# A change to a kernel

A Trainium2 kernel in Tile for eight cores. Each change is traced through the code before it is run; then its result is given, and at the end why.

## The inputs

From the reference program:

~~~python
kernel_name = 'mk_macaron_d1_jaxref_r8_a850a0'
_drawn_inputs = setup_float32
def setup_float32(seed: int=0):
    np.random.seed(seed)
    _w = jnp.asarray
    def _L0_attn_setup():
        import jax, jax.numpy as jnp
        import numpy as np
        D_MODEL = 128
        NUM_HEADS = 16
        HEAD_DIM = D_MODEL // NUM_HEADS
        ALPHA = 1.0
        key = jax.random.key(0)
        ks = jax.random.split(key, 9)
        B, T, D = (2, 256, D_MODEL)
        s = 1.0 / np.sqrt(D)
        inp = {'x': jax.random.normal(ks[0], (B, T, D), dtype=jnp.float32), 'Wq': jax.random.uniform(ks[1], (D, D), jnp.float32, -s, s), 'bq': jax.random.uniform(ks[2], (D,), jnp.float32, -s, s), 'Wk': jax.random.uniform(ks[3], (D, D), jnp.float32, -s, s), 'bk': jax.random.uniform(ks[4], (D,), jnp.float32, -s, s), 'Wv': jax.random.uniform(ks[5], (D, D), jnp.float32, -s, s), 'bv': jax.random.uniform(ks[6], (D,), jnp.float32, -s, s), 'Wo': jax.random.uniform(ks[7], (D, D), jnp.float32, -s, s), 'bo': jax.random.uniform(ks[8], (D,), jnp.float32, -s, s)}
        return inp
    _L0_attn_in = _L0_attn_setup()
    def _L0_ffn_setup():
        import jax, jax.numpy as jnp
        import numpy as np
        B, T, D, E, K = (2, 256, 128, 8, 2)
        H = 2 * D
        key = jax.random.key(0)
        ks = jax.random.split(key, 5)
        s = 0.02
        return {'x': jax.random.normal(ks[0], (B, T, D), jnp.float32), 'Wr': jax.random.normal(ks[1], (D, E), jnp.float32) * s, 'br': jnp.zeros((E,), jnp.float32), 'W1': jax.random.normal(ks[2], (E, D, H), jnp.float32) * s, 'b1': jnp.zeros((E, H), jnp.float32), 'W2': jax.random.normal(ks[3], (E, H, D), jnp.float32) * s, 'b2': jnp.zeros((E, D), jnp.float32)}
    _L0_ffn_in = _L0_ffn_setup()
    _d = {'L0_attn_x': _L0_attn_in['x'], 'L0_attn_Wq': _L0_attn_in['Wq'], 'L0_attn_bq': _L0_attn_in['bq'], 'L0_attn_Wk': _L0_attn_in['Wk'], 'L0_attn_bk': _L0_attn_in['bk'], 'L0_attn_Wv': _L0_attn_in['Wv'], 'L0_attn_bv': _L0_attn_in['bv'], 'L0_attn_Wo': _L0_attn_in['Wo'], 'L0_attn_bo': _L0_attn_in['bo'], 'L0_ffn_Wr': _L0_ffn_in['Wr'], 'L0_ffn_br': _L0_ffn_in['br'], 'L0_ffn_W1': _L0_ffn_in['W1'], 'L0_ffn_b1': _L0_ffn_in['b1'], 'L0_ffn_W2': _L0_ffn_in['W2'], 'L0_ffn_b2': _L0_ffn_in['b2']}
    _x0 = _d['L0_attn_x']
    _d['L0_attn_x'] = jax.random.normal(jax.random.fold_in(jax.random.key(0), 1), (32, 256, 128), dtype=_x0.dtype)
    del _x0
    return _d
def setup_float32(seed=0):
    import zlib
    import numpy as np
    out = dict(_drawn_inputs(seed))
    spreads = {'L0_ffn_br': (0.0, 0.1), 'L0_ffn_b1': (0.0, 0.555), 'L0_ffn_b2': (0.0, 0.1)}
    factors = {'L0_attn_bq': 8.0, 'L0_attn_bk': 8.0}
    for name, (base, spread) in spreads.items():
        noise = np.random.default_rng([zlib.crc32(name.encode()), seed]).standard_normal(out[name].shape)
        drawn = base * np.exp(spread * noise) if base else spread * noise
        out[name] = jnp.asarray(drawn.astype(out[name].dtype))
    for name, factor in factors.items():
        out[name] = (out[name] * factor).astype(out[name].dtype)
    return out
def setup_inputs():
    return {k: jnp.asarray(v).astype(jnp.bfloat16) for k, v in setup_float32(0).items()}
~~~

## The kernel

This version passes the check below.

~~~python
import numpy as np
import ml_dtypes
import concourse.bass as bass
from concourse import mybir
F32 = mybir.dt.float32
BF = mybir.dt.bfloat16
ACTF = mybir.ActivationFunctionType
ALU = mybir.AluOpType
NB = 4
E = 8
H = 16
PAD = 2.0 ** 127
GROUPS = [list(range(8))]
ACT_EXPERTS = (4, 5, 6, 7)
DVE_EXPERTS = (0, 1, 2, 3)
BY_PE = ((1, 0), (1, 1), (2, 2), (2, 3))
def input_shard_spec():
    return {"L0_attn_x": (("core_a", "core_b", "hbm"), None, None)}
def _consts():
    i = np.arange(256)
    q = np.zeros((32, 256), np.float32)
    k = np.zeros((32, 256), np.float32)
    q[16], k[16] = -i, 1.0
    q[17], k[17] = 1.0, i
    for r, blk in enumerate([1, 2, 3, 4, 5, 6, 7, 9, 10, 11, 12, 13, 14, 15]):
        q[18 + r] = np.where(i // 16 < blk, -30000.0, 0.0)
        k[18 + r] = np.where(i // 16 == blk, 1.0, 0.0)
    ident = np.eye(128, dtype=np.float32)
    return np.concatenate([ident, np.tile(q, (4, 1)), np.tile(k, (4, 1))], axis=1).astype(ml_dtypes.bfloat16)
def _expert_rows():
    return np.repeat(np.eye(E, dtype=np.float32), 128, axis=1).astype(ml_dtypes.bfloat16)
class Bank:
    def __init__(self, tc):
        self.tc = tc
        self.first = None
    def mm(self, out, lhsT, rhs):
        nc = self.tc.nc
        first = self.first is None
        ins = nc.tensor.matmul(out, lhsT, rhs, start=first, stop=True, skip_group_check=True)
        if first:
            self.first = ins
        else:
            self.tc.add_manual_dep(
                ins.ins, self.first.ins.name,
                mybir.DependencyInfo(mybir.DependencyClass.NoSync, mybir.DependencyReason.DATA),
                reason="bank clear first")
        return ins
def run(*gens):
    live = [[0.0, k, g, w] for k, (g, w) in enumerate(gens)]
    while live:
        live.sort(key=lambda r: (r[0], r[1]))
        r = live[0]
        try:
            next(r[2])
            r[0] += r[3]
        except StopIteration:
            live.remove(r)
def kernel(tc, ins, outs):
    nc = tc.nc
    out = outs[0]
    x_in = ins["L0_attn_x"]
    ET = mybir.EngineType
    import contextlib
    with contextlib.ExitStack() as st:
        cpool = st.enter_context(tc.sbuf_pool(name="const", bufs=1))
        wpool = st.enter_context(tc.sbuf_pool(name="work", bufs=2))
        ps = st.enter_context(tc.psum_pool(name="ps", bufs=1))
        tags = {}
        def small(shape, dt, name):
            tags[name] = tags.get(name, 0) + 1
            return wpool.tile(shape, dt, name=name, tag=f"{name}_{tags[name]}", bufs=1)
        def ring(shape, dt, name, bufs):
            return wpool.tile(shape, dt, name=name, tag=name, bufs=bufs)
        def bank(shape, dt, name, tag):
            return ps.tile(shape, dt, name=name, tag=tag, bufs={"a": 1, "w": 2, "S": 4, "acc": 1}[tag])
        xb = cpool.tile([128, NB, 2, 128], BF, name="xb")
        xv = x_in.rearrange("b (p t) d -> p b t d", t=2)
        cst_d = nc.inline_tensor(_consts(), name="csts")
        cst = cpool.tile([128, 640], BF, name="cst")
        ident = cst[:, 0:128]
        posq = cst[:, 128:384]
        posk = cst[:, 384:640]
        erow_d = nc.inline_tensor(_expert_rows(), name="erows")
        erow = cpool.tile([E, E * 128], BF, name="erow")
        Wr = ins["L0_ffn_Wr"]
        wr_raw = cpool.tile([128, E], BF, name="wr_raw")
        wr_b = cpool.tile([128, E], BF, name="wr_b")
        wrf = cpool.tile([128, E], F32, name="wrf")
        wr_hi = cpool.tile([128, E], BF, name="wr_hi")
        wr_lo = cpool.tile([128, E], BF, name="wr_lo")
        W1 = ins["L0_ffn_W1"]
        w1_raw = cpool.tile([128, E, 256], BF, name="w1_raw")
        w1_b = cpool.tile([128, E, 256], BF, name="w1_b")
        w1 = cpool.tile([128, E, 256], BF, name="w1")
        w2 = cpool.tile([128, E, 2, 128], BF, name="w2")
        b2 = cpool.tile([E, 128], BF, name="b2")
        wn = cpool.tile([128, 4, 128], BF, name="wn")
        bn = cpool.tile([128, 3], BF, name="bn")
        bo = cpool.tile([1, 128], BF, name="bo")
        blk = st.enter_context(tc.block(name="body", schedule_with_timeline_sim=True))
        nc.sync.dma_start(out=xb[:], in_=xv)
        nc.scalar.dma_start(out=cst[:, 0:128], in_=cst_d[:, 0:128])
        nc.gpsimd.dma_start(out=wr_b[0:127], in_=Wr[127:128, :].partition_broadcast(127))
        nc.scalar.dma_start(out=wr_raw[0:127], in_=Wr[0:127, :])
        nc.sync.dma_start(out=w1_raw[0:127], in_=W1[:, 0:127, :].rearrange("e d h -> d e h"))
        nc.gpsimd.dma_start(out=wr_hi[127:128], in_=ins["L0_ffn_br"][None, :])
        nc.scalar.dma_start(out=w1_b[0:127], in_=W1[:, 127, :].partition_broadcast(127))
        nc.sync.dma_start(out=erow[:], in_=erow_d[:, :])
        nc.sync.dma_start(out=w1[127:128], in_=ins["L0_ffn_b1"][None, :, :])
        for k, nm in enumerate("qkvo"):
            (nc.gpsimd if k < 2 else nc.sync).dma_start(out=wn[:, k], in_=ins["L0_attn_W" + nm][:, :])
        for k, nm in enumerate("qkv"):
            nc.sync.dma_start(out=bn[:, k:k + 1], in_=ins["L0_attn_b" + nm][:, None])
        nc.sync.dma_start(out=w2[:], in_=ins["L0_ffn_W2"].rearrange("e (k p) d -> p e k d", p=128))
        nc.sync.dma_start(out=b2[:], in_=ins["L0_ffn_b2"][:, :])
        nc.sync.dma_start(out=bo[:], in_=ins["L0_attn_bo"][None, :])
        nc.sync.dma_start(out=cst[:, 128:640], in_=cst_d[:, 128:640])
        ones1 = cpool.tile([1, 128], BF, name="ones1")
        eps = cpool.tile([128, 1], F32, name="eps")
        nc.vector.memset(eps[:], 1e-5)
        nc.vector.memset(ones1[:], 1.0)
        nc.vector.memset(wr_lo[:], 0.0)
        nc.scalar.preload_act_table_set("natural_log_exp_and_others")
        xh_all = cpool.tile([128, 12, 2, 128], BF, name="xh_all")
        nc.vector.memset(xh_all[:, :, :, 127:128], 1.0)
        lg_all = cpool.tile([128, 16, 14], F32, name="lg_all")
        nc.vector.memset(lg_all[:], PAD)
        v_all = cpool.tile([128, NB, 2, H, 9], BF, name="v_all")
        wq = cpool.tile([128, 4, 128], BF, name="wq")
        wk = cpool.tile([128, 2, 128], BF, name="wk")
        wv = cpool.tile([128, 128], BF, name="wv")
        wo = cpool.tile([128, 128], BF, name="wo")
        nc.gpsimd.memset(wq[:], 0.0)
        nc.gpsimd.memset(wk[:], 0.0)
        for b in range(NB):
            nc.gpsimd.memset(v_all[:, b, :, :, 8:9], 1.0)
        routed = {}
        cnt = {"xh": 0, "m": 0}
        def router_weights():
            nc.vector.tensor_tensor(wrf[0:127], wr_raw[0:127], wr_b[0:127], ALU.subtract)
            nc.vector.tensor_copy(wr_hi[0:127], wrf[0:127])
            nc.vector.tensor_tensor(wr_lo[0:127], wrf[0:127], wr_hi[0:127], ALU.subtract)
        def attn_weights():
            weff = cpool.tile([128, 3, 128], BF, name="weff")
            c127 = cpool.tile([128, 3], F32, name="c127")
            nc.vector.tensor_copy(c127[:], wn[:, 0:3, 127])
            for k in range(3):
                nc.gpsimd.tensor_scalar(weff[:, k, 0:127], wn[:, k, 0:127], c127[:, k:k + 1], None, ALU.subtract)
            nc.vector.tensor_copy(weff[:, :, 127], bn[:])
            yield
            pt = bank([128, 4, 128], BF, "pt_w", "S")
            for k in range(3):
                nc.tensor.transpose(pt[:, k], weff[:, k], ident)
            nc.tensor.transpose(pt[:, 3], wn[:, 3], ident)
            src = pt.rearrange("p k (g m d) -> p k g m d", g=4, m=4)
            wq5 = wq.rearrange("p v (g m d) -> p v g m d", g=4, m=4)
            wk5 = wk.rearrange("p v (g m d) -> p v g m d", g=4, m=4)
            for mp in range(4):
                nc.vector.tensor_copy(wq5[:, mp, :, mp % 2], src[:, 0, :, mp])
            for s in range(2):
                nc.vector.tensor_copy(wk5[:, s, :, 0:2], src[:, 1, :, 2 * s:2 * s + 2])
            nc.scalar.copy(wv[:], pt[:, 2])
            nc.scalar.copy(wo[:], pt[:, 3])
            yield
        def layernorm(x, nm, nb=1, fast=False, tag="a"):
            stt = small([128, nb, 2, 6], F32, f"bnst{nb}")
            mv = small([128, nb, 2, 2], F32, f"mv{nb}")
            for b in range(nb):
                for t in range(2):
                    nc.vector.bn_stats(stt[:, b, t], x[:, b, t])
                for t in range(2):
                    nc.vector.bn_aggr(mv[:, b, t], stt[:, b, t])
            rs = small([128, nb, 2], F32, f"rs{nb}")
            nc.scalar.activation(rs[:], mv[:, :, :, 1], ACTF.Ln, bias=eps[:], scale=1.0)
            nc.scalar.activation(rs[:], rs[:], ACTF.Exp, scale=-0.5)
            nm_ = small([128, nb, 1], F32, f"nmr{nb}")
            nc.vector.scalar_tensor_tensor(nm_[:], mv[:, :, 0, 0:1], -1.0, rs[:, :, 0:1], ALU.mult, ALU.mult)
            xTs = []
            for b in range(nb):
                xh = xh_all[:, cnt["xh"]]
                cnt["xh"] += 1
                if nm == "a" or fast:
                    nc.scalar.activation(xh[:, 0, 0:127], x[:, b, 0, 0:127], ACTF.Identity, bias=nm_[:, b], scale=rs[:, b, 0:1])
                else:
                    nc.gpsimd.tensor_scalar(xh[:, 0, 0:127], x[:, b, 0, 0:127], rs[:, b, 0:1], nm_[:, b], ALU.mult, ALU.add)
                (nc.gpsimd if nb > 1 and not fast else nc.vector).tensor_scalar(xh[:, 1, 0:127], x[:, b, 1, 0:127], mv[:, b, 1, 0:1], rs[:, b, 1:2], ALU.subtract, ALU.mult)
                pt = bank([128, 2, 128], BF, "pt_x", tag)
                for t in (1, 0):
                    nc.tensor.transpose(pt[:, t], xh[:, t], ident)
                xT = small([128, 256], BF, "xT")
                if fast and b:
                    nc.scalar.copy(xT[:], pt.rearrange("p t d -> p (t d)"))
                elif nm == "a":
                    nc.vector.tensor_copy(xT.rearrange("p (d t) -> p t d", t=2), pt[:])
                else:
                    nc.vector.tensor_copy(xT[:], pt.rearrange("p t d -> p (t d)"))
                xTs.append(xT)
            return xTs
        def router(xTs, tag):
            nb = len(xTs)
            n = 2 * nb
            lp = bank([128, n, E], F32, "lp", tag)
            bk = Bank(tc)
            for b, xT in enumerate(xTs):
                for t in range(2):
                    bk.mm(lp[:, 2 * b + t], xT[:, bass.ts(t, 128)], wr_hi[:])
                    bk.mm(lp[:, 2 * b + t], xT[:, bass.ts(t, 128)], wr_lo[:])
            lg = lg_all[:, 2 * cnt["m"]:2 * cnt["m"] + n]
            cnt["m"] += nb
            nc.vector.tensor_copy(lg[:, :, 0:E], lp[:])
            m8 = small([128, n, 8], F32, f"m8{nb}")
            rep = small([128, n, 14], F32, f"rep{nb}")
            for t in range(n):
                nc.vector.max(m8[:, t], lg[:, t, 0:E])
            d = small([128, n, E], F32, f"dl{nb}")
            nc.vector.tensor_tensor(d[:], lg[:, :, 0:E], m8[:, :, 0:1].to_broadcast([128, n, E]), ALU.subtract)
            ex = small([128, n, E], F32, f"ex{nb}")
            nc.scalar.activation(ex[:], d[:], ACTF.Exp)
            nc.vector.memset(m8[:, :, 2:8], PAD)
            for t in range(n):
                nc.vector.match_replace(rep[:, t], m8[:, t], lg[:, t], -PAD)
            em = small([128, n, E], F32, f"em{nb}")
            nc.vector.scalar_tensor_tensor(em[:], rep[:, :, 0:E], -PAD, ex[:], ALU.is_equal, ALU.mult)
            sm = small([128, n], F32, f"sm{nb}")
            nc.vector.reduce_sum(sm[:], em[:], axis=mybir.AxisListType.X)
            rc = small([128, n], F32, f"rc{nb}")
            nc.vector.reciprocal(rc[:], sm[:])
            gt = small([128, n, E], BF, f"gt{nb}")
            nc.vector.scalar_tensor_tensor(gt[:], em[:], 0.5, rc[:].unsqueeze(2).to_broadcast([128, n, E]), ALU.mult, ALU.mult)
            gp = bank([E, n, 128], BF, "gp", tag)
            for t in range(n):
                nc.tensor.transpose(gp[:, t], gt[:, t], ident)
            gT = small([E, n * 128], BF, f"gT{nb}")
            if nb > 1 and tag == "S":
                nc.scalar.copy(gT[:], gp.rearrange("e t p -> e (t p)"))
            else:
                nc.vector.tensor_copy(gT[:], gp.rearrange("e t p -> e (t p)"))
            return gT
        def spread_dma(gT, nb):
            gd = nc.dram_tensor(f"gd{cnt['m']}", [E, 256 * nb], BF)
            nc.sync.dma_start(out=gd[:, :], in_=gT[:])
            Gs = []
            for b in range(nb):
                G = small([128, E, 256], BF, "G")
                nc.sync.dma_start(out=G[:], in_=gd[:, bass.ts(b, 256)].partition_broadcast(128))
                Gs.append(G)
            return Gs
        def route(keys, x, fast=False, tag="a"):
            nb = len(keys)
            xTs = layernorm(x, "f", nb, fast, tag)
            yield
            if fast:
                router_weights()
            gT = router(xTs, tag)
            Gs = [None] * nb if keys[0] in BY_PE else spread_dma(gT, nb)
            for b, key in enumerate(keys):
                routed[key] = (xTs[b], gT[:, bass.ts(b, 256)], Gs[b])
            yield
        n_act = len(ACT_EXPERTS)
        e0 = ACT_EXPERTS[0]
        def ffn(key, x, xo):
            xT, gT, G = routed.pop(key)
            gx = small([128, n_act, 256], BF, "gx")
            if G is None:
                G = small([128, 4, 256], BF, "Gpe")
                for e in (0, 4, 2, 6):
                    gp = bank([128, 2, 256], F32, "gb", "w")
                    for k in range(2):
                        nc.tensor.matmul(gp[:, k], erow[:, bass.ts(e + k, 128)], gT, start=True, stop=True)
                    if e < 4:
                        nc.scalar.copy(G[:, e:e + 2], gp[:])
                    else:
                        nc.vector.tensor_tensor(gx[:, e - e0:e - e0 + 2], gp[:], xT[:].unsqueeze(1).to_broadcast([128, 2, 256]), ALU.mult)
            else:
                nc.vector.tensor_tensor(gx[:, 0:2], G[:, e0:e0 + 2], xT[:].unsqueeze(1).to_broadcast([128, 2, 256]), ALU.mult)
                for k in range(2, n_act):
                    nc.gpsimd.tensor_tensor(gx[:, k], G[:, e0 + k], xT[:], ALU.mult)
            yield
            acc = bank([128, 2, 128], F32, "acc", "acc")
            bk = Bank(tc)
            for t in range(2):
                bk.mm(acc[:, t], gT[:, bass.ts(t, 128)], b2[:])
            order = (0, 4, 1, 5, 2, 6, 3, 7)
            pend = []
            def second(e, hd):
                for k in range(2):
                    for t in range(2):
                        bk.mm(acc[:, t], hd[:, k, bass.ts(t, 128)], w2[:, e, k])
            for e in order:
                hp = bank([128, 2, 256], F32, "hp", "w")
                on_act = e in ACT_EXPERTS
                rhs = gx[:, e - e0] if on_act else xT[:]
                for k in range(2):
                    nc.tensor.matmul(hp[:, k], w1[:, e, bass.ts(k, 128)], rhs, start=True, stop=True)
                hd = ring([128, 2, 256], BF, "hd", 10)
                if on_act:
                    nc.scalar.activation(hd[:], hp[:], ACTF.Relu)
                else:
                    nc.vector.scalar_tensor_tensor(hd[:], hp[:], 0.0, G[:, e].unsqueeze(1).to_broadcast([128, 2, 256]), ALU.max, ALU.mult)
                pend.append((e, hd))
                if len(pend) > 2:
                    second(*pend.pop(0))
                yield
            for p in pend:
                second(*p)
            nc.vector.tensor_tensor(xo, acc[:], x, ALU.add)
            yield
        qkv = {}
        def attn_pre(b, x):
            (xT,) = layernorm(x, "a", tag="S")
            yield
            q = small([128, 4, 256], BF, "q")
            kk = small([128, 2, 256], BF, "kk")
            for s in range(2):
                qp = bank([128, 2, 256], F32, "qp", "S")
                for k in range(2):
                    nc.tensor.matmul(qp[:, k], wq[:, 2 * s + k], xT[:], start=True, stop=True)
                nc.vector.scalar_tensor_tensor(q[:, 2 * s:2 * s + 2], qp[:], 0.35355339059327373, posq.unsqueeze(1).to_broadcast([128, 2, 256]), ALU.mult, ALU.add)
                yield
                if s == 0:
                    kp = bank([128, 2, 256], F32, "kp", "S")
                    for k in range(2):
                        nc.tensor.matmul(kp[:, k], wk[:, k], xT[:], start=True, stop=True)
                    nc.vector.tensor_tensor(kk[:], kp[:], posk.unsqueeze(1).to_broadcast([128, 2, 256]), ALU.add)
                    yield
            vp = bank([128, 2, 128], F32, "vp", "S")
            va = v_all[:, b]
            for t in range(2):
                nc.tensor.matmul(vp[:, t], xT[:, bass.ts(t, 128)], wv[:], start=True, stop=True)
            nc.scalar.copy(va[:, :, :, 0:8], vp.rearrange("p t (h d) -> p t h d", d=8))
            qkv[b] = (q, kk, va)
            yield
        pvs = {}
        def attn_sm(b):
            q, kk, va = qkv[b]
            p0s = {}
            p1s = {}
            for s in range(2):
                for g2 in (0, 2):
                    sps = [bank([128, 2, 256], F32, "sp", "S") for _ in range(2)]
                    for m in range(2):
                        for k, sp in enumerate(sps):
                            gs = slice(32 * (g2 + k), 32 * (g2 + k) + 32)
                            nc.tensor.matmul(sp[:, m], kk[gs, s, 0:128], q[gs, 2 * s + m], start=True, stop=True)
                    for k, sp in enumerate(sps):
                        p0 = ring([128, 2, 256], BF, "p0", 16)
                        nc.scalar.activation(p0[:], sp[:], ACTF.Exp)
                        nc.gpsimd.affine_select(p0[:, :, 0:128], p0[:, :, 0:128], [[0, 2], [1, 128]], ALU.is_ge, 0.0, base=0, channel_multiplier=-1)
                        p0s[(s, g2 + k)] = p0
                        yield
            for g2 in (0, 2):
                sps = [bank([128, 4, 128], F32, "sp1", "S") for _ in range(2)]
                for mp in range(4):
                    for k, sp in enumerate(sps):
                        gs = slice(32 * (g2 + k), 32 * (g2 + k) + 32)
                        nc.tensor.matmul(sp[:, mp], kk[gs, mp // 2, 128:256], q[gs, mp, 128:256], start=True, stop=True)
                for k, sp in enumerate(sps):
                    p1 = ring([128, 4, 128], BF, "p1", 8)
                    nc.scalar.activation(p1[:], sp[:], ACTF.Exp)
                    nc.gpsimd.affine_select(p1[:], p1[:], [[0, 4], [1, 128]], ALU.is_ge, 0.0, base=0, channel_multiplier=-1)
                    p1s[g2 + k] = p1
                    yield
            qkv[b] = (p0s, p1s, va)
        def attn_pv(b, tag):
            p0s, p1s, va = qkv.pop(b)
            pv = bank([128, 2, H, 9], F32, "pv", tag)
            pvs[b] = pv
            bk = Bank(tc)
            for s in range(2):
                for g in range(4):
                    for m in range(2):
                        h = 4 * g + 2 * s + m
                        for t in range(2):
                            bk.mm(pv[:, t, h], p0s[(s, g)][:, m, bass.ts(t, 128)], va[:, 0, h])
            for g in range(4):
                for mp in range(4):
                    h = 4 * g + mp
                    bk.mm(pv[:, 1, h], p1s[g][:, mp], va[:, 1, h])
            yield
        def attn_post(b, x, xo, tag):
            pv = pvs.pop(b)
            rc = small([128, 2, H], F32, "rcd")
            nc.vector.reciprocal(rc[:], pv[:, :, :, 8])
            o = small([128, 2, 128], BF, "o")
            for t in range(2):
                nc.vector.tensor_tensor(o[:, t].rearrange("p (h d) -> p h d", d=8), pv[:, t, :, 0:8], rc[:, t].unsqueeze(2).to_broadcast([128, H, 8]), ALU.mult)
            yield
            op = bank([128, 2, 128], BF, "op", tag)
            for t in range(2):
                nc.tensor.transpose(op[:, t], o[:, t], ident)
            oT = small([128, 256], BF, "oT")
            nc.vector.tensor_copy(oT.rearrange("p (t d) -> p t d", t=2), op.rearrange("p b (d t) -> p t b d", t=2))
            yp = bank([128, 2, 128], F32, "yp", tag)
            bk2 = Bank(tc)
            for t in range(2):
                bk2.mm(yp[:, t], oT[:, bass.ts(t, 128)], wo[:])
                bk2.mm(yp[:, t], ones1[:], bo[:])
            nc.vector.tensor_tensor(xo, yp[:], x, ALU.add)
            yield
        x1 = cpool.tile([128, NB, 2, 128], F32, name="x1")
        x2 = cpool.tile([128, NB, 2, 128], F32, name="x2")
        x3 = [cpool.tile([128, 256], BF, name=f"x3_{b}") for b in range(NB)]
        every = [cpool.tile([128, 8, 256], BF, name=f"ev{b}") for b in range(NB)]
        ov = out.rearrange("(r b) (p t) d -> b p r (t d)", r=8, t=2)
        def R1(b):
            return route([(1, k) for k in b], xb[:, b[0]:b[-1] + 1], fast=b[0] == 0, tag="S" if b[0] else "a")
        def R2(b, tag):
            return route([(2, b)], x2[:, b:b + 1], tag=tag)
        def M1(b):
            return ffn((1, b), xb[:, b], x1[:, b])
        def pre(b):
            return attn_pre(b, x1[:, b:b + 1])
        def sm(b):
            return attn_sm(b)
        def post(b):
            tag = "S" if b == NB - 1 else "a"
            yield from attn_pv(b, tag)
            yield from attn_post(b, x1[:, b], x2[:, b], tag)
            yield from R2(b, tag)
        def step(g, n=-1):
            while n:
                if next(g, g) is g:
                    return
                n -= 1
        def seq(*gens):
            for g in gens:
                yield from g
        with tc.collective(replica_groups=GROUPS, shared_outs=[e[:] for e in every], sems=4) as cc:
            def M2(b):
                yield from ffn((2, b), x2[:, b], x3[b].rearrange("p (t d) -> p t d", t=2))
                cc.remote_dma_broadcast_einops(every[b][:], x3[b][:], remote_sem=cc.sems[b], repeat="R p f -> S p R f")
                yield
            def store(b):
                cc.wait_inc(cc.sems[b], 16, acquire=[every[b][:]])
                n = 2 if b == NB - 1 else 1
                for k in range(n):
                    sl = slice(8 // n * k, 8 // n * (k + 1))
                    (nc.scalar if k else nc.sync).dma_start(out=ov[b, :, sl], in_=every[b][:, sl])
            run((R1([0, 1]), 1))
            r23 = R1([2, 3])
            step(r23, 1)
            for k in range(4):
                sl = slice(2 * k, 2 * k + 2)
                (nc.gpsimd if k > 1 else nc.vector).tensor_tensor(w1[0:127, sl], w1_raw[0:127, sl], w1_b[0:127, sl], ALU.subtract)
            run((attn_weights(), 1))
            junk = bank([128, 2, 256], F32, "junk", "w")
            for k in range(40):
                nc.tensor.matmul(junk[:, k % 2], ident, xb[:, 0], start=True, stop=True)
            run((M1(0), 1))
            step(r23)
            run((pre(0), 1))
            def slot(b, fill):
                s, p = sm(b), (pre(b + 1) if b + 1 < NB else iter(()))
                if b:
                    step(s, 4)
                    step(p, 1)
                    step(s, 4)
                    step(p)
                    step(s)
                else:
                    step(s)
                    run((fill.pop(0), 1))
                    step(p)
                run((post(b), 1))
                for f in fill:
                    run((f, 1))
            slot(0, [M1(1), M1(2)])
            slot(1, [M1(3)])
            slot(2, [M2(0)])
            slot(3, [M2(1)])
            store(0)
            run((M2(2), 1))
            store(1)
            run((M2(3), 1))
            store(2)
            store(3)
~~~

## The check

Each version is built for the chip and then run in the instruction-level simulator with its race detector on. The run must end, and the outputs must be finite and agree with the reference within bounds. A version can fail by a data race, a semaphore race, a deadlock, NaN or inf, wrong values, a read of memory that it has not written, or a refusal by the build. The simulator fills memory that was never written with NaN and refuses most reads of bytes that still belong to an earlier tile. Tile gives a tile its slot at its first write; tiles of one tag take their slots in the order in which the code first writes them, while other ready work may be reordered; a deadlock over slots is found when the kernel is built.

## Change 1, to the kernel above

~~~diff
--- before.py
+++ after.py
@@ -10,6 +10,7 @@
 E = 8
 H = 16
 PAD = 2.0 ** 127
+S_MAX = 70.0
 GROUPS = [list(range(8))]
 ACT_EXPERTS = (4, 5, 6, 7)
 DVE_EXPERTS = (0, 1, 2, 3)
@@ -26,7 +27,10 @@
         q[18 + r] = np.where(i // 16 < blk, -30000.0, 0.0)
         k[18 + r] = np.where(i // 16 == blk, 1.0, 0.0)
     ident = np.eye(128, dtype=np.float32)
-    return np.concatenate([ident, np.tile(q, (4, 1)), np.tile(k, (4, 1))], axis=1).astype(ml_dtypes.bfloat16)
+    head = np.arange(128) // 8
+    same = (head[:, None] == head[None, :]).astype(np.float32)
+    mine = (head[:, None] == np.arange(H)[None, :]).astype(np.float32)
+    return np.concatenate([ident, same, mine, np.tile(q, (4, 1)), np.tile(k, (4, 1))], axis=1).astype(ml_dtypes.bfloat16)
 def _expert_rows():
     return np.repeat(np.eye(E, dtype=np.float32), 128, axis=1).astype(ml_dtypes.bfloat16)
 class Bank:
@@ -66,20 +70,28 @@
         wpool = st.enter_context(tc.sbuf_pool(name="work", bufs=2))
         ps = st.enter_context(tc.psum_pool(name="ps", bufs=1))
         tags = {}
+        spool = st.enter_context(tc.sbuf_pool(name="slow", bufs=1))
+        slow = []
         def small(shape, dt, name):
+            if slow:
+                return spool.tile(shape, dt, name="s_" + name, tag="s_" + name, bufs=1)
             tags[name] = tags.get(name, 0) + 1
             return wpool.tile(shape, dt, name=name, tag=f"{name}_{tags[name]}", bufs=1)
         def ring(shape, dt, name, bufs):
+            if slow:
+                return spool.tile(shape, dt, name="s_" + name, tag="s_" + name, bufs=3)
             return wpool.tile(shape, dt, name=name, tag=name, bufs=bufs)
         def bank(shape, dt, name, tag):
             return ps.tile(shape, dt, name=name, tag=tag, bufs={"a": 1, "w": 2, "S": 4, "acc": 1}[tag])
         xb = cpool.tile([128, NB, 2, 128], BF, name="xb")
         xv = x_in.rearrange("b (p t) d -> p b t d", t=2)
         cst_d = nc.inline_tensor(_consts(), name="csts")
-        cst = cpool.tile([128, 640], BF, name="cst")
+        cst = cpool.tile([128, 784], BF, name="cst")
         ident = cst[:, 0:128]
-        posq = cst[:, 128:384]
-        posk = cst[:, 384:640]
+        same = cst[:, 128:256]
+        mine = cst[:, 256:272]
+        posq = cst[:, 272:528]
+        posk = cst[:, 528:784]
         erow_d = nc.inline_tensor(_expert_rows(), name="erows")
         erow = cpool.tile([E, E * 128], BF, name="erow")
         Wr = ins["L0_ffn_Wr"]
@@ -99,7 +111,7 @@
         bo = cpool.tile([1, 128], BF, name="bo")
         blk = st.enter_context(tc.block(name="body", schedule_with_timeline_sim=True))
         nc.sync.dma_start(out=xb[:], in_=xv)
-        nc.scalar.dma_start(out=cst[:, 0:128], in_=cst_d[:, 0:128])
+        nc.scalar.dma_start(out=cst[:, 0:272], in_=cst_d[:, 0:272])
         nc.gpsimd.dma_start(out=wr_b[0:127], in_=Wr[127:128, :].partition_broadcast(127))
         nc.scalar.dma_start(out=wr_raw[0:127], in_=Wr[0:127, :])
         nc.sync.dma_start(out=w1_raw[0:127], in_=W1[:, 0:127, :].rearrange("e d h -> d e h"))
@@ -114,8 +126,13 @@
         nc.sync.dma_start(out=w2[:], in_=ins["L0_ffn_W2"].rearrange("e (k p) d -> p e k d", p=128))
         nc.sync.dma_start(out=b2[:], in_=ins["L0_ffn_b2"][:, :])
         nc.sync.dma_start(out=bo[:], in_=ins["L0_attn_bo"][None, :])
-        nc.sync.dma_start(out=cst[:, 128:640], in_=cst_d[:, 128:640])
+        nc.sync.dma_start(out=cst[:, 272:784], in_=cst_d[:, 272:784])
+        brow = cpool.tile([1, 2, 128], BF, name="brow")
+        for k, nm in enumerate("qk"):
+            nc.gpsimd.dma_start(out=brow[:, k], in_=ins["L0_attn_b" + nm][None, :])
         ones1 = cpool.tile([1, 128], BF, name="ones1")
+        ones = cpool.tile([128, 128], BF, name="ones")
+        nc.vector.memset(ones[:], 1.0)
         eps = cpool.tile([128, 1], F32, name="eps")
         nc.vector.memset(eps[:], 1e-5)
         nc.vector.memset(ones1[:], 1.0)
@@ -126,23 +143,56 @@
         lg_all = cpool.tile([128, 16, 14], F32, name="lg_all")
         nc.vector.memset(lg_all[:], PAD)
         v_all = cpool.tile([128, NB, 2, H, 9], BF, name="v_all")
-        wq = cpool.tile([128, 4, 128], BF, name="wq")
-        wk = cpool.tile([128, 2, 128], BF, name="wk")
-        wv = cpool.tile([128, 128], BF, name="wv")
-        wo = cpool.tile([128, 128], BF, name="wo")
-        nc.gpsimd.memset(wq[:], 0.0)
-        nc.gpsimd.memset(wk[:], 0.0)
+        def attn_weight_tiles(pool, nm):
+            W = [pool.tile([128, 4, 128], BF, name="wq" + nm), pool.tile([128, 2, 128], BF, name="wk" + nm),
+                 pool.tile([128, 128], BF, name="wv" + nm), pool.tile([128, 128], BF, name="wo" + nm),
+                 pool.tile([1, 128], BF, name="bos" + nm)]
+            nc.gpsimd.memset(W[0][:], 0.0)
+            nc.gpsimd.memset(W[1][:], 0.0)
+            return W
+        W_fast = attn_weight_tiles(cpool, "")
         for b in range(NB):
             nc.gpsimd.memset(v_all[:, b, :, :, 8:9], 1.0)
         routed = {}
-        cnt = {"xh": 0, "m": 0}
+        cnt = {"xh": 0, "m": 0, "gd": 0}
         def router_weights():
             nc.vector.tensor_tensor(wrf[0:127], wr_raw[0:127], wr_b[0:127], ALU.subtract)
             nc.vector.tensor_copy(wr_hi[0:127], wrf[0:127])
             nc.vector.tensor_tensor(wr_lo[0:127], wrf[0:127], wr_hi[0:127], ALU.subtract)
-        def attn_weights():
-            weff = cpool.tile([128, 3, 128], BF, name="weff")
-            c127 = cpool.tile([128, 3], F32, name="c127")
+        def guard():
+            pt = bank([128, 2, 128], BF, "pt_g", "S")
+            for k in range(2):
+                nc.tensor.transpose(pt[:, k], wn[:, k], ident)
+            wT = small([128, 2, 128], BF, "wT")
+            nc.scalar.copy(wT[:], pt[:])
+            brs = small([1, 2, 128], BF, "brs")
+            nc.gpsimd.tensor_scalar(brs[:], brow[:], 0.125, None, ALU.mult)
+            gg = bank([128, 2, 128], F32, "gg", "S")
+            bk = Bank(tc)
+            for k in range(2):
+                bk.mm(gg[:, k], wT[:, k], wT[:, k])
+                bk.mm(gg[:, k], brow[:, k], brs[:, k])
+            gk = small([128, 128], F32, "gk")
+            nc.vector.tensor_tensor(gk[:], gg[:, 1], same, ALU.mult)
+            pr = small([128, 128], F32, "pr")
+            rsum = small([128, 1], F32, "rsum")
+            nc.vector.scalar_tensor_tensor(pr[:], gg[:, 0], 1.0, gk[:], ALU.mult, ALU.mult, accum_out=rsum[:])
+            rb = small([128, H], BF, "rb")
+            nc.vector.tensor_scalar(rb[:], mine, rsum[:], None, ALU.mult)
+            fp = bank([128, H], F32, "fp", "S")
+            nc.tensor.matmul(fp[:], ones[:], rb[:], start=True, stop=True)
+            mx = small([128, 1], F32, "mx")
+            nc.vector.reduce_max(mx[:], fp[:], axis=mybir.AxisListType.X)
+            limit = S_MAX ** 2 * 8 / (136.0 ** 2 * 1.04)
+            safe = small([128, 1], F32, "safe")
+            nc.vector.tensor_scalar(safe[:], mx[:], limit, None, ALU.is_le)
+            flag = small([1, 1], mybir.dt.int32, "flag")
+            nc.vector.tensor_scalar(flag[:], mx[0:1], limit, None, ALU.is_gt)
+            return safe, flag
+        def attn_weights(W, scale):
+            wq, wk, wv, wo, bo_ = W
+            weff = small([128, 3, 128], BF, "weff")
+            c127 = small([128, 3], F32, "c127")
             nc.vector.tensor_copy(c127[:], wn[:, 0:3, 127])
             for k in range(3):
                 nc.gpsimd.tensor_scalar(weff[:, k, 0:127], wn[:, k, 0:127], c127[:, k:k + 1], None, ALU.subtract)
@@ -155,12 +205,14 @@
             src = pt.rearrange("p k (g m d) -> p k g m d", g=4, m=4)
             wq5 = wq.rearrange("p v (g m d) -> p v g m d", g=4, m=4)
             wk5 = wk.rearrange("p v (g m d) -> p v g m d", g=4, m=4)
+            one = 1.0 if scale is None else scale[:]
             for mp in range(4):
-                nc.vector.tensor_copy(wq5[:, mp, :, mp % 2], src[:, 0, :, mp])
+                nc.vector.tensor_scalar(wq5[:, mp, :, mp % 2], src[:, 0, :, mp], one, None, ALU.mult)
             for s in range(2):
                 nc.vector.tensor_copy(wk5[:, s, :, 0:2], src[:, 1, :, 2 * s:2 * s + 2])
             nc.scalar.copy(wv[:], pt[:, 2])
-            nc.scalar.copy(wo[:], pt[:, 3])
+            nc.scalar.activation(wo[:], pt[:, 3], ACTF.Copy, scale=one)
+            nc.gpsimd.tensor_scalar(bo_[:], bo[:], 1.0 if scale is None else scale[0:1], None, ALU.mult)
             yield
         def layernorm(x, nm, nb=1, fast=False, tag="a"):
             stt = small([128, nb, 2, 6], F32, f"bnst{nb}")
@@ -177,8 +229,12 @@
             nc.vector.scalar_tensor_tensor(nm_[:], mv[:, :, 0, 0:1], -1.0, rs[:, :, 0:1], ALU.mult, ALU.mult)
             xTs = []
             for b in range(nb):
-                xh = xh_all[:, cnt["xh"]]
-                cnt["xh"] += 1
+                if slow:
+                    xh = small([128, 2, 128], BF, "xh")
+                    nc.gpsimd.memset(xh[:, :, 127:128], 1.0)
+                else:
+                    xh = xh_all[:, cnt["xh"]]
+                    cnt["xh"] += 1
                 if nm == "a" or fast:
                     nc.scalar.activation(xh[:, 0, 0:127], x[:, b, 0, 0:127], ACTF.Identity, bias=nm_[:, b], scale=rs[:, b, 0:1])
                 else:
@@ -205,8 +261,12 @@
                 for t in range(2):
                     bk.mm(lp[:, 2 * b + t], xT[:, bass.ts(t, 128)], wr_hi[:])
                     bk.mm(lp[:, 2 * b + t], xT[:, bass.ts(t, 128)], wr_lo[:])
-            lg = lg_all[:, 2 * cnt["m"]:2 * cnt["m"] + n]
-            cnt["m"] += nb
+            if slow:
+                lg = small([128, n, 14], F32, "lg")
+                nc.vector.memset(lg[:], PAD)
+            else:
+                lg = lg_all[:, 2 * cnt["m"]:2 * cnt["m"] + n]
+                cnt["m"] += nb
             nc.vector.tensor_copy(lg[:, :, 0:E], lp[:])
             m8 = small([128, n, 8], F32, f"m8{nb}")
             rep = small([128, n, 14], F32, f"rep{nb}")
@@ -237,7 +297,8 @@
                 nc.vector.tensor_copy(gT[:], gp.rearrange("e t p -> e (t p)"))
             return gT
         def spread_dma(gT, nb):
-            gd = nc.dram_tensor(f"gd{cnt['m']}", [E, 256 * nb], BF)
+            cnt["gd"] += 1
+            gd = nc.dram_tensor(f"gd{cnt['gd']}", [E, 256 * nb], BF)
             nc.sync.dma_start(out=gd[:, :], in_=gT[:])
             Gs = []
             for b in range(nb):
@@ -252,13 +313,13 @@
             if fast:
                 router_weights()
             gT = router(xTs, tag)
-            Gs = [None] * nb if keys[0] in BY_PE else spread_dma(gT, nb)
+            Gs = [None] * nb if keys[0] in BY_PE and not slow else spread_dma(gT, nb)
             for b, key in enumerate(keys):
                 routed[key] = (xTs[b], gT[:, bass.ts(b, 256)], Gs[b])
             yield
         n_act = len(ACT_EXPERTS)
         e0 = ACT_EXPERTS[0]
-        def ffn(key, x, xo):
+        def ffn(key, x, xo, scale=None):
             xT, gT, G = routed.pop(key)
             gx = small([128, n_act, 256], BF, "gx")
             if G is None:
@@ -303,10 +364,11 @@
                 yield
             for p in pend:
                 second(*p)
-            nc.vector.tensor_tensor(xo, acc[:], x, ALU.add)
+            nc.vector.scalar_tensor_tensor(xo, acc[:], 1.0 if scale is None else scale[:], x, ALU.mult, ALU.add)
             yield
         qkv = {}
-        def attn_pre(b, x):
+        def attn_pre(b, x, W):
+            wq, wk, wv = W[:3]
             (xT,) = layernorm(x, "a", tag="S")
             yield
             q = small([128, 4, 256], BF, "q")
@@ -324,7 +386,7 @@
                     nc.vector.tensor_tensor(kk[:], kp[:], posk.unsqueeze(1).to_broadcast([128, 2, 256]), ALU.add)
                     yield
             vp = bank([128, 2, 128], F32, "vp", "S")
-            va = v_all[:, b]
+            va = vs[:] if slow else v_all[:, b]
             for t in range(2):
                 nc.tensor.matmul(vp[:, t], xT[:, bass.ts(t, 128)], wv[:], start=True, stop=True)
             nc.scalar.copy(va[:, :, :, 0:8], vp.rearrange("p t (h d) -> p t h d", d=8))
@@ -377,7 +439,8 @@
                     h = 4 * g + mp
                     bk.mm(pv[:, 1, h], p1s[g][:, mp], va[:, 1, h])
             yield
-        def attn_post(b, x, xo, tag):
+        def attn_post(b, x, xo, tag, W):
+            wo, bo_ = W[3:]
             pv = pvs.pop(b)
             rc = small([128, 2, H], F32, "rcd")
             nc.vector.reciprocal(rc[:], pv[:, :, :, 8])
@@ -394,9 +457,53 @@
             bk2 = Bank(tc)
             for t in range(2):
                 bk2.mm(yp[:, t], oT[:, bass.ts(t, 128)], wo[:])
-                bk2.mm(yp[:, t], ones1[:], bo[:])
+                bk2.mm(yp[:, t], ones1[:], bo_[:])
             nc.vector.tensor_tensor(xo, yp[:], x, ALU.add)
             yield
+        def attn_sm_max(b):
+            q, kk, va = qkv[b]
+            p0s = {(s, g): small([128, 2, 256], BF, f"p0_{s}{g}") for s in range(2) for g in range(4)}
+            p1s = {g: small([128, 4, 128], BF, f"p1_{g}") for g in range(4)}
+            for h in range(H):
+                g, mp = divmod(h, 4)
+                gs = slice(32 * g, 32 * g + 32)
+                for i in range(2):
+                    sp = bank([128, 256], F32, "sx", "S")
+                    nc.tensor.matmul(sp[:], q[gs, mp, bass.ts(i, 128)], kk[gs, mp // 2], start=True, stop=True)
+                    ss = small([128, 256], F32, "ss")
+                    nc.vector.tensor_copy(ss[:], sp[:])
+                    nc.gpsimd.affine_select(ss[:], ss[:], [[-1, 256]], ALU.is_ge, -3.0e38, base=128 * i, channel_multiplier=1)
+                    mx = small([128, 1], F32, "mxs")
+                    nc.vector.reduce_max(mx[:], ss[:], axis=mybir.AxisListType.X)
+                    nc.vector.tensor_scalar(ss[:], ss[:], mx[:], -1.0e30, ALU.subtract, ALU.max)
+                    pm = small([128, 256], BF, "pm")
+                    nc.scalar.activation(pm[:], ss[:], ACTF.Exp)
+                    tp = bank([128, 2, 128], BF, "tp", "S")
+                    for j in range(i + 1):
+                        nc.tensor.transpose(tp[:, j], pm[:, bass.ts(j, 128)], ident)
+                    nc.vector.tensor_copy(p0s[(mp // 2, g)][:, mp % 2, bass.ts(i, 128)], tp[:, 0])
+                    if i:
+                        nc.vector.tensor_copy(p1s[g][:, mp], tp[:, 1])
+            qkv[b] = (p0s, p1s, va)
+        def slow_path():
+            slow.append(1)
+            nonlocal vs
+            vs = spool.tile([128, 2, H, 9], BF, name="s_v")
+            nc.gpsimd.memset(vs[:, :, :, 8:9], 1.0)
+            W = attn_weight_tiles(spool, "_s")
+            run((attn_weights(W, None), 1))
+            for b in range(NB):
+                x1s = small([128, 1, 2, 128], F32, "x1s")
+                x2s = small([128, 2, 128], F32, "x2s")
+                run((route([(0, b)], xb[:, b:b + 1]), 1))
+                run((ffn((0, b), xb[:, b], x1s[:, 0]), 1))
+                run((attn_pre(b, x1s[:], W), 1))
+                attn_sm_max(b)
+                run((attn_pv(b, "a"), 1))
+                run((attn_post(b, x1s[:, 0], x2s[:], "a", W), 1))
+                nc.vector.tensor_copy(xb[:, b], x2s[:])
+            slow.pop()
+        vs = None
         x1 = cpool.tile([128, NB, 2, 128], F32, name="x1")
         x2 = cpool.tile([128, NB, 2, 128], F32, name="x2")
         x3 = [cpool.tile([128, 256], BF, name=f"x3_{b}") for b in range(NB)]
@@ -407,15 +514,15 @@
         def R2(b, tag):
             return route([(2, b)], x2[:, b:b + 1], tag=tag)
         def M1(b):
-            return ffn((1, b), xb[:, b], x1[:, b])
+            return ffn((1, b), xb[:, b], x1[:, b], safe)
         def pre(b):
-            return attn_pre(b, x1[:, b:b + 1])
+            return attn_pre(b, x1[:, b:b + 1], W_fast)
         def sm(b):
             return attn_sm(b)
         def post(b):
             tag = "S" if b == NB - 1 else "a"
             yield from attn_pv(b, tag)
-            yield from attn_post(b, x1[:, b], x2[:, b], tag)
+            yield from attn_post(b, x1[:, b], x2[:, b], tag, W_fast)
             yield from R2(b, tag)
         def step(g, n=-1):
             while n:
@@ -437,12 +544,16 @@
                     sl = slice(8 // n * k, 8 // n * (k + 1))
                     (nc.scalar if k else nc.sync).dma_start(out=ov[b, :, sl], in_=every[b][:, sl])
             run((R1([0, 1]), 1))
+            safe, flag = guard()
             r23 = R1([2, 3])
             step(r23, 1)
             for k in range(4):
                 sl = slice(2 * k, 2 * k + 2)
                 (nc.gpsimd if k > 1 else nc.vector).tensor_tensor(w1[0:127, sl], w1_raw[0:127, sl], w1_b[0:127, sl], ALU.subtract)
-            run((attn_weights(), 1))
+            run((attn_weights(W_fast, safe), 1))
+            unsafe = nc.values_load(flag[0:1, 0:1], min_val=0, max_val=1)
+            with tc.If(unsafe > 0, preferred_fallthrough_block=False, name="unsafe"):
+                slow_path()
             junk = bank([128, 2, 256], F32, "junk", "w")
             for k in range(40):
                 nc.tensor.matmul(junk[:, k % 2], ident, xb[:, 0], start=True, stop=True)
~~~

### Trace

1. Hunks in order.
   - `S_MAX` is new. `_consts` gains `same` [128,128] and `mine` [128,16].
   - Pool `spool` and list `slow` are added; `small` and `ring` switch pool when `slow` is non-empty.
   - `cst` grows to 784 columns with new slices and DMA ranges. New tiles `brow` [1,2,128] and `ones` [128,128].
   - `attn_weight_tiles` builds `W_fast`; counter `gd` is added; `guard` uses tag S banks `pt_g`, `gg`, `fp`.
   - `attn_weights` takes a scale. `layernorm`, `router`, `route`, `attn_pre` get slow branches. `ffn` scales `acc`. `attn_post` takes `W`.
   - `attn_sm_max`, `slow_path`, `vs` are new; `values_load` and `tc.If` sit before `junk`.

2. Do the constant columns agree? The concatenation is 128+128+16+256+256 = 784. `mine = cst[:, 256:272]`, `posq = cst[:, 272:528]`, `posk = cst[:, 528:784]`. The DMAs cover 0:272 and 272:784. Every column is written and every slice lands on its block.

3. Does the guard form the right Gram matrix? `c127` takes `wn[:, 0:3, 127]` per partition and the bias goes into `weff[:, :, 127]`, so partitions of `wn` are outputs. `wT` is therefore [in, out], and `bk.mm(gg[:, k], wT[:, k], wT[:, k])` gives W Wᵀ over outputs, where heads are blocks of 8. `brow` times `brow/8` adds bbᵀ/8, matching an augmented vector of squared length 128+8 = 136. The masked product summed over a head bounds the score squared by 136²·F/8, which is what `limit` inverts.

4. PSUM state in `gg`: four matmuls share one bank. The first has `start=True`; the second accumulates on columns 0-127. The third writes columns 128-255, whose bits the first cleared, so it overwrites, and the fourth adds. The Trainium skill (PSUM) states just this for disjoint columns after one `first_mm`. The manual dependency keeps the clear first.

5. Operands of the guard. `gk` reads PSUM `gg[:, 1]` and SBUF `same`; `pr` reads PSUM `gg[:, 0]` and SBUF `gk`; each has one PSUM tensor. `brs` is GpSimd from SBUF `brow`. `accum_out=rsum[:]` is fp32, so no low-precision accumulation arises there. `rb` is a bf16 elementwise product, not a sum; the sum over partitions is the fp32 matmul into `fp` by `ones`, which `nc.vector.memset(ones[:], 1.0)` writes. `flag` is int32 0 or 1. Whether the builder accepts `accum_out` on this call is not decided by the printed lines.

6. Which side does the branch take? Weights are uniform in ±0.0884, variance 0.0026, so a diagonal entry of W Wᵀ is near 0.333. The bias times 8 has variance 0.167; divided by 8 it adds 0.021 on average, at most 0.0625. A head gives about 8·0.354² = 1.0, with off-diagonal terms of order 0.01 to 0.02; a large head is perhaps 1.2. `limit` is 4900·8/(18496·1.04) = 2.04. So `safe` is 1.0, `flag` is 0, and bf16 rounding of `rb` does not bridge that gap. The slow path is built but not executed.

7. Fast-path values with `safe` = 1.0: wq copied times 1, `wo` by Copy with a [128,1] scale, `bo_` times `scale[0:1]`, and `acc*1 + x`. The Trainium skill (ScalarE) allows a per-partition scale operand. `bo_` has one partition and so does its scalar. All results equal the former ones. `safe` is bound by `safe, flag = guard()` before any `M1` call, so the closure resolves.

8. Does `guard` or `attn_weights` read anything unwritten? `wn` and `brow` are fully loaded by DMAs; `wq` and `wk` are zeroed in `attn_weight_tiles`; `bo` is loaded. `weff` is written over 0:127 and 127. Closed.

9. PSUM slots: could S stall? `guard` takes `pt_g`, `gg`, `fp`, each consumed by ops that follow in the code; with four slots no tile waits on a later one. `r23` has run only its layernorm, whose `pt_x` banks are drained by the `xT` copies before the `If`, so no PSUM tile is held across it. Inside: `pv` on tag a is fully read by `o` before `op` takes the slot; `op` is read by `oT` before `yp`.

10. SBUF slots in the slow path, with `bufs=1` except `s_hd`. `s_xT` is first the FFN's, last read by the `hp` matmuls and `gx`, then rewritten in `attn_pre`, later in code. `s_hd` has 3 slots: at the third expert `pend` holds 3, one is popped by `second`, and the fourth write waits only for that one. At the last expert two remain and are drained. `x1s` for b=1 is written after `attn_post` of b=0 read it. `s_ss`, `s_mxs`, `s_pm` each cycle 32 times per b with their readers before the next write. The 12 tiles `p0_*`, `p1_*` have distinct tags. No cycle appears.

11. Slow code legality. `affine_select` and `memset` on GpSimd touch SBUF only. `sp` is [128,256] fp32, 1 KiB. `tp[:, 1]` is read only when `i` is 1, when it was transposed. Fill -3.0e38 minus a maximum stays finite and is then raised to -1e30. `vs` is bound in `kernel` before the call, so `nonlocal vs` is legal. DRAM names stay unique through `cnt["gd"]`.

12. Space. Const pool, rounding to 32 B: 46720 through `x3`, plus `every` 16384, gives 63104. Work pool: layernorm 7808, router 7744, G 16384, gx 16384, Gpe 8192, hd 10240, q 8192, kk 4096, p0 16384, p1 8192, rcd/o/oT 4608, guard 2208, weff and c127 800: 111232. Slow pool: p0/p1 12288, G 4096, gx 2048, hd 3072, q and kk 3072, x1s/x2s 2048, weights 2304, weff and c127 800, v 576, ss/mxs/pm 1568, rcd/o/oT 1152, xh/xT/gT 1536, router and statistics 768: 35328. The sum is 209664 against about 208 KiB, so about 3,200 bytes remain. It fits, narrowly; a few unlisted builder constants would still fit.

13. Ordering around the branch. `xb` is rewritten only in the branch, after both layernorms in the code; later readers (`junk`, `M1`) come after it. Tile tracks these tiles and puts in the waits. The branch precedes every remote broadcast and all cores share weights, so all take the same side. How `tc.If` behaves inside `tc.block` and an open collective is not shown.

14. Weighing: no certain fault was found. The riskiest points are the roughly 3.2 KB of space and builder acceptance of the branch; the riskiest new access is `values_load` of `flag`, closed by the write of `flag` in `guard`. The forecast is a pass, with a build refusal as the main alternative.

Verdict before the run: it passes the check (chance of passing: 75 in 100).

### Result

The version passed the check.

## Why change 1 passed

A near version deadlocked:

~~~text
concourse.bass_interp.DeadlockException: Deadlock detected!
Tile bo_163 (needed by I-335, InstTensorScalarPtr from kernel.py::215) is waiting for a slot of tag 'bo' (without tag= or offset=, a tile's tag is its name) of pool 'const' (bufs=1); all of that tag's slots are held by bo_121.
Tile p0_4691 (needed by I-4692, InstActivation from kernel.py::409) is waiting for a slot of tag 'p0' (without tag= or offset=, a tile's tag is its name) of pool 'work' (bufs=16); all of that tag's slots are held by p0_4069, p0_4072, p0_4081, p0_4084, p0_4111, p0_4114, p0_4123, p0_4126, p0_4381, p0_4384, p0_4393, p0_4396, p0_4423, p0_4426, p0_4435, p0_4438.
[cut]
~~~

From that version to this one:

~~~diff
--- before.py
+++ after.py
@@ -147,5 +147,5 @@
             W = [pool.tile([128, 4, 128], BF, name="wq" + nm), pool.tile([128, 2, 128], BF, name="wk" + nm),
                  pool.tile([128, 128], BF, name="wv" + nm), pool.tile([128, 128], BF, name="wo" + nm),
-                 pool.tile([1, 128], BF, name="bo" + nm)]
+                 pool.tile([1, 128], BF, name="bos" + nm)]
             nc.gpsimd.memset(W[0][:], 0.0)
             nc.gpsimd.memset(W[1][:], 0.0)
~~~

The easiest place to break was the new scaled bias tile in `attn_weight_tiles`. The const pool has `bufs=1`, and a tile without `tag=` takes its name as its tag; the message says so. The loaded bias is already `bo = cpool.tile([1, 128], BF, name="bo")`. For the fast weights `nm` is empty, so `name="bo" + nm` would ask for that same single slot.

The near version did so. `nc.gpsimd.tensor_scalar(bo_[:], bo[:], ...)` is the first write of the new tile and also a read of the old one. The message names both: `bo_163`, needed by I-335 (InstTensorScalarPtr), waits for tag 'bo', held by `bo_121`. The old tile cannot be released until its readers finish, and that instruction is one of them, so it waits on itself. The `p0_4691` line is likely a consequence: `bk2.mm(yp[:, t], ones1[:], bo_[:])` cannot run, so later work backs up.

`name="bos" + nm` gives the tile its own tag, so input and output hold separate slots. `wq`, `wk`, `wv`, `wo` meet no other const tile of the same name, and the slow copies carry `_s` in `spool`. The remaining risks did not bite: the SBUF sum fits, and by the estimate of step 6 `flag` is 0 for these inputs.

On a chip. No chip run of this version is shown, and a pass in the simulator leaves that open.

The trace in hindsight. Steps 6, 7 and 12 carry the pass: `limit` recounts to 2.04 against a head sum near 1, a scale of 1.0 leaves values unchanged, and 63104 + 111232 + 35328 = 209664 recounts exactly, about 3,200 bytes under the limit of about 208 KiB.

The gap is tag names. Step 8 asks who loads `bo`, and steps 9 and 10 check PSUM and slow-pool slots, but none compares the names of the new const tiles with existing ones, where the near version failed.

The pass settles the doubts that steps 5, 12 and 13 left to unseen builder behaviour: `accum_out`, the space, and `tc.If` within the block and collective. The slow arm was built; by step 6 its values were not run.

To carry over. When a change adds tiles without `tag=` to a `bufs=1` pool, compare each computed name, with an empty suffix too, against the pool's existing names. In such a pool, a tile that shares a tag with the input of its own first write cannot get the slot if that tag has only one (bufs=1).
